# A change to a kernel

A Trainium2 kernel in raw Bass. Each change is traced through the code before it is run; then its result is given, and at the end why.

## The inputs

From the reference program:

~~~python
kernel_name = 'mk_seq_preln_d1_jaxref_r4_8b9ab8'
~~~

The reference program's inputs, by name, type and shape:

~~~text
L0_attn_x: float32 [2, 1024, 512]
L0_attn_Wq: float32 [512, 64]
L0_attn_Wk: float32 [512, 64]
L0_attn_Wv: float32 [512, 128]
L0_attn_Wo: float32 [128, 512]
L0_attn_Wb: float32 [512, 64]
L0_attn_bb: float32 [64]
L0_attn_Wd: float32 [512, 64]
L0_attn_bd: float32 [64]
L0_ffn_w1: float32 [1408, 512]
L0_ffn_w2: float32 [1408, 512]
L0_ffn_w3: float32 [512, 1408]
~~~

## The kernel

This version passes the check below. Parts that the changes do not touch are left out, as marked.

~~~python
import concourse.bass as bass
from concourse import mybir
from contextlib import ExitStack
class Steps:
    def __init__(self):
        self.n = 0
    def next(self):
        self.n += 1
        return self.n
def build_gated_delta_ternary_ffn(nc, x, Wq, Wk, Wv, Wo, Wb, bb, Wd, bd, w1, w2, w3, out):
    f32, f16, u32 = mybir.dt.float32, mybir.dt.float16, mybir.dt.uint32
    ALU, ACT, AX = mybir.AluOpType, mybir.ActivationFunctionType, mybir.AxisListType
    B, T, D = x.shape
    K, V, H = Wq.shape[1], Wv.shape[1], w1.shape[0]
    P = 128
    C = T // P
    DT, HT = D // P, H // P
    G = C // 2
    NL = 7
    FRONT = C
    QUICK = (0, 1, 3)
    GATED = 4
    LN_EPS, Q_EPS = 1e-5, 1e-8
    WN = HT * D
# ... lines 25 to 31 stand in the diff
    QS = 3
    assert B == 2 and 2 * K == P and V == P and DT == 4 and XS * D ** 0.5 < 65504 and XS_FAST * (8 * D) ** 0.5 < 65504 and HS * D < 65504
    x_v = x.rearrange("b (c p) d -> p b c d", p=P)
    out_v = out.rearrange("b (c p) d -> p b c d", p=P)
    wn_v = [w.rearrange("(j p) c -> p j c", p=P) for w in (w1, w2)]
    w3_v = w3.rearrange("(t p) c -> p t c", p=P)
    ctx = ExitStack()
    with ctx:
# ... lines 40 to 46 left out
        XT = DT * 512
        w_nat = sb("w_nat", [P, 3 * WN + XT])
        nat = [w_nat[:, at:at + WN] for at in (0, WN + XT, 2 * WN + XT)]
        w12T, w3T = sb("w12T", [P, 2 * DT, H], f16), sb("w3T", [P, HT, D], f16)
        w_proj = sb("w_proj", [P, 3, DT, P])
        wqk, wbd, wv = (w_proj[:, n, :, :] for n in range(3))
        wo = sb("wo", [P, D])
# ... lines 54 to 61 left out
        xsum = x_wide[:, 0:4 * HP].rearrange("p (n d) -> p n d", n=4)
        xn2_flat = x_wide[:, 4 * HP:8 * HP]
        xs = sb("xs", [P, B, 2, D], f16)
        xnT = sb("xnT", [P, 2, DT, B, P])
# ... lines 66 to 72 left out
        ident16 = ident[:, :].bitcast(f16)
# ... lines 74 to 80 left out
        q12 = sb("q12", [P, QS, 2, D], f16)
        spare = xn[:, 0, :, :].rearrange("p b d -> p (b d)").bitcast(f16).rearrange("p (s d) -> p s d", d=D)
        q3 = spare[:, 0:QS, :]
        xs_odd = xn[:, 0, :, :].rearrange("p b d -> p (b d)").bitcast(f16).rearrange("p (b s d) -> p b s d", b=B, s=2)
        GT = sb("GT", [P, P])
        own = sb("own", [P, 2, P])
# ... lines 87 to 93 stand in the diff
        up = q12[:, :, :, :].rearrange("p q a n -> p (q a n)")[:, 0:4 * 512].bitcast(f32).rearrange("p (s n) -> p s n", s=2)
        hid32 = late[:, 2 * 512:4 * 512].rearrange("p (s n) -> p s n", s=2)
        X_odd = w12T[:, :, H - 4 * P:H].bitcast(f32)
        class Scratch:
            def __init__(self, flat):
                self.sp = flat[:, 0:2 * P].rearrange("p (a n) -> p a n", a=2)
# ... lines 100 to 120 stand in the diff
        pco = [oc[:, b * 512:(b + 1) * 512] for b in range(B)]
        own_at = oc[:, :].rearrange("p (b n) -> p b n", b=B)[:, :, 2 * P:2 * P + 1]
        gt_at = oc[:, :].rearrange("p (b n) -> p b n", b=B)[:, :, P:P + K]
        upd_at = lev[:, 0:P]
        xb_in = [[sem(f"x_in{c}_{b}") for b in range(B)] for c in range(C)]
# ... lines 126 to 143 left out
        ABS = (slice(0, 2), slice(2, 3))
# ... lines 145 to 148 left out
        w12_in = [sem(f"w12_in{n}") for n in range(QS)]
        w3_in = [sem(f"w3_in{n}") for n in range(QS)]
# ... lines 151 to 157 left out
        gate_done, up_done = sem("gate_done"), sem("up_done")
        sig_ready, hid_ready, hi_ready, lo_ready = (sem("sig_ready"), sem("hid_ready"), sem("hi_ready"),
                                                    sem("lo_ready"))
        sums_ready, T_ready = sem("sums_ready"), sem("T_ready")
# ... lines 162 to 185 left out
        def half(b):
            return slice(b * K, (b + 1) * K)
# ... lines 188 to 196 left out
        def factors(c, l):
            n = P // 2 ** (l + 1)
            at = 2 * (2 * P - P // 2 ** l * 2)
            return tmk[:, c % 2, at:at + 4 * n]
        def scratch(c):
            return (scratch_front if c < GATED else scratch_late)[c % 2]
# ... lines 203 to 212 left out
        UNITS = HT + DT
        LAST = (G - 1, DT - 1)
        PE_AFTER = {"levels": (2, 7), "o": (4, 9), "wo": (5, 10)}
        DVE_AFTER = {"chain0": (0, 5), "chain1": (0, 5), "masks": (2, 7), "state": (4, 9),
                     "resid": (5, 11), "norm2": (5, 11), "apply": (6, 12), "xlo": (7, 12)}
        ACT_AFTER = {"gt": (2, 7), "oT": (4, 9), "xhi": (7, 12)}
        POOL_AFTER = {"fetch": (0, 3), "norm2": (6, 11), "xlo": (7, 12)}
        SP_AFTER = {"turn": (7, 12)}
        DOWN = 2 * HT
# ... lines 222 to 230 stand in the diff
                    "xlo": (DOWN, DOWN + 1), "xloS": (None, DOWN + 1), "norm2a": (8.5, 11.5), "norm2b": (9, HT + 1),
                    "apply": (10, DOWN), "sums": (None, DOWN)}
        ACT_FAST = {"gt": (0, None), "oT": (2, 9), "xhiN": (HT, HT + 2), "xhiS": (HT + 1, HT + 2)}
        POOL_FAST = {"fetch": (-1, 0), "sums0": (10, None), "sums1": (11, None), "norm2": (9, HT + 1),
                     "xlo": (HT + 1, None)}
        SP_FAST = {"turn": (HT, HT + 1)}
        def placed(plain, next_fast, fast):
            at = {}
            for g in range(G - 1):
                for s, units in (fast if g in FAST else next_fast if g + 1 in FAST else plain).items():
                    for k, u in enumerate(units):
                        if u is not None:
                            key = (g, u) if u >= 0 else (g - 1, UNITS + u)
                            at.setdefault(key, []).append((s, 2 * g + 2 + k))
            return at
# ... lines 246 to 252 stand in the diff
        W3_AT = {4: (0, 1), 5: (2, 3), 6: (4,), 7: (5, 6), 8: (7, 8), 9: (9, 10)}
# ... lines 254 to 262 stand in the diff
        def xT(g):
            at = WN + g * XT
            return w_nat[:, at:at + XT].bitcast(f16).rearrange("p (s t n) -> p s t n", s=2, t=DT)
        def xT_tile(c, b):
            at = 2 * (c % 2) + b
            return xT(c // 2)[:, :, :, at * P:(at + 1) * P].rearrange("p s t n -> p (s t) n")
        def xn2(b):
            return xn2_flat[:, (1 - b) * D:(2 - b) * D]
        def xT_S(g):
            at = WN + XS_AT[g][0]
            return w_nat[:, at:at + 4 * 2 * HP].bitcast(f16).rearrange("p (n s t m) -> p n s t m", n=4, s=2, t=2)
        def xT_N(g):
            at = WN + XS_AT[g][1]
            return w_nat[:, at:at + 3 * 2 * HP].bitcast(f16).rearrange("p (n s t m) -> p n s t m", n=3, s=2, t=2)
        def A11(b):
            return xn2(b)[:, 0:HP]
        def A12(b):
            return xn2(b)[:, HP:D]
        def is_fast(c):
            return c // 2 in FAST
        def scale_of(c):
            return XS_FAST if is_fast(c) else XS
        def fast_n(g, u):
            return FAST.index(g) * HT + u
# ... lines 287 to 290 left out
        def down_bank(g, n):
            if g in FAST:
                return (pd, bank[1], bank[0], pd, bank[2])[n]
            return bank[(2 * HT + n) % 3]
        def hid_at(g, part, j, m):
            at = (m % 2 * 2 + m // 2 if g in FAST else m) * P
            return hid[:, part, j, at:at + P]
        def tiles(ap):
            return ap.rearrange("p (t n) -> p t n", t=DT)
# ... lines 300 to 305 left out
        def _(sp_):
# ... lines 307 to 310 left out
            def load_w(n, h):
                if n < 2:
                    at = slice(0, 6) if h == 0 else slice(6, HT)
                    sp_.dma_start(nat[n].rearrange("p (j c) -> p j c", j=HT)[:, at, :], wn_v[n][:, at, :]
                                  ).then_inc(w_in[n][h], 16)
                else:
                    at = slice(2 * h, 2 * h + 2)
                    sp_.dma_start(nat[2].rearrange("p (t r) -> p t r", t=DT)[:, at, :], w3_v[:, at, :]
# ... lines 319 to 333 left out
            sp_.dma_start(wo[:, :], Wo).then_inc(wo_in, 16)
# ... lines 335 to 338 left out
            def turn_x(c):
                if is_fast(c):
                    cols = slice(c % 2 * P, (c % 2 + 1) * P)
                    sp_.wait_ge(xlo1_ready, c + 1)
                    sp_.dma_start_transpose(xT_N(c // 2)[:, :, :, :, cols].rearrange("p n s t m -> p (n s t) m"),
                                            flat_N[c % 2]).then_inc(xT_in, 16)
                    sp_.wait_ge(xlo0_ready, c + 1)
                    sp_.dma_start_transpose(xT_S(c // 2)[:, :, :, :, cols].rearrange("p n s t m -> p (n s t) m"),
# ... lines 347 to 352 left out
            def turn_w12(j):
                sp_.wait_ge(quantised12, j + 1)
                sp_.dma_start_transpose(w12T[:, :, j * P:(j + 1) * P],
                                        q12[:, j % QS, :, :].rearrange("p a n -> p (a n)")
                                        ).then_inc(w12_in[j % QS], 16)
            def turn_w3(j):
# ... lines 359 to 361 left out
                sp_.dma_start_transpose(w3T[:, j, :].rearrange("p (t n) -> p t n", t=DT), q3[:, j % QS, :]
                                        ).then_inc(w3_in[j % QS], 16)
            def store_y(g, m):
                if (g, m) == LAST:
                    for h in range(2):
                        cols = slice(h * D // 2, (h + 1) * D // 2)
                        sp_.wait_ge(y_ready, 4 * g + m + 1 + h)
                        sp_.dma_start(out_v[:, m % 2, 2 * g + m // 2, cols],
                                      x_sb[:, m % 2, 2 * g + m // 2, cols]).then_inc(y_stored, 16)
# ... lines 371 to 379 left out
            for g in range(G):
                for u in range(UNITS):
                    if g == 0:
                        for j in W12_AT.get(u, ()):
                            turn_w12(j)
                        for j in W3_AT.get(u, ()):
# ... lines 386 to 390 left out
            sp_.wait_ge(y_stored, 16 * (4 * G + 1))
        @block.gpsimd
        def _(pool):
# ... lines 394 to 428 left out
            def gates(c):
                s = scratch(c)
                pool.wait_ge(z_copied, c + 1)
                pool.wait_ge(bias_in, 64)
                nc.gpsimd.tensor_scalar(s.z_pos, kept(c, 2, 3), bias[:, 1:2], 0.0, ALU.add, ALU.max)
                pool.wait_ge(z_ready, c + 1)
                pool.wait_ge(u_ready, c + 1)
                link(nc.gpsimd.tensor_tensor(s.sp[:, 0, :], s.u_1, s.e_d, ALU.subtract))
                link(nc.gpsimd.tensor_tensor(s.sp[:, 1, :], s.z_pos, s.z_ln, ALU.add))
                link(nc.gpsimd.tensor_tensor(s.sp[:, 1, :], s.sp[:, 1, :], s.sp[:, 0, :], ALU.subtract))
                link(nc.gpsimd.tensor_tensor(kept(c, 2, 3), s.sp[:, 1, :], kept(c, 1, 2), ALU.mult))
                pool.wait_ge(beta_ready, c + 1)
                nc.gpsimd.tensor_tensor(kept(c, 1, 2), kept(c, 0, 1), kept(c, 3, 4),
                                        ALU.mult).then_inc(stored, 1)
            def fetch(c):
                pool.wait_ge(beta_ready, c + 1)
                if c > 1:
                    pool.wait_ge(state_ready, c - 1)
                for l in range(NL):
                    t = (kept(c, 3, 4) if l == 0 else tot_of(c, l)).rearrange("p (n two) -> p n two", two=2)
                    m = factors(c, l).rearrange("p (a n two) -> p a n two", a=2, two=2)
                    prod = nc.gpsimd.tensor_tensor(tot_of(c, l + 1), t[:, :, 0], t[:, :, 1], ALU.mult)
                    if l < NL - 1:
                        prod.then_inc(pool_steps, 1)
                    nc.gpsimd.tensor_copy(m[:, 0, :, 1], t[:, :, 0])
                    turn = nc.gpsimd.tensor_copy(m[:, 1, :, 0], t[:, :, 1])
                    if l < NL - 1:
                        pool.wait_ge(pool_steps, st.next())
                turn.then_inc(factors_ready, 1)
                nc.gpsimd.tensor_tensor(own[:, c % 2, :], kept(c, 0, 1), Gk(c, 0), ALU.mult).then_inc(own_ready, 1)
            def round12(j):
                for n in range(2):
                    at = nat[n][:, j * D:(j + 1) * D]
                    done = nc.gpsimd.tensor_scalar(at, at, inv[:, n:n + 1], ROUND, ALU.mult, ALU.add)
                done.then_inc(pool_rounded12, 1)
            def round3(k):
                t, h = k % DT, k // DT
                at = nat[2][:, t * H + R3_CUT[h]:t * H + R3_CUT[h + 1]]
                nc.gpsimd.tensor_scalar(at, at, inv[:, 2:3], ROUND, ALU.mult, ALU.add).then_inc(pool_rounded3, 1)
            def norm2(c):
                pool.wait_ge(stats2_ready, c + 1)
                rstd(c, C + c, mv2, rs2, scale_of(c)).then_inc(rstd2_ready, 1)
            def attn(s, c):
                if s == "fetch":
                    fetch(c)
                if s == "norm2":
                    norm2(c)
                if s == "sums0":
                    sums0(c)
                if s == "sums1":
                    sums1(c)
                if s == "xlo":
                    xlo(c)
            def xlo(c):
                if c > 1:
                    pool.wait_ge(xT_in, 16 * B * (c - 1))
                if is_fast(c):
                    pool.wait_ge(xhi_ready, B * c + 2)
                    for n in range(4):
                        done = nc.gpsimd.tensor_tensor(split_S[c % 2][:, n, 1, :], xsum[:, n, :],
                                                       split_S[c % 2][:, n, 0, :], ALU.subtract)
                    done.then_inc(xlo0_ready, 1)
                    return
                pool.wait_ge(xhi_ready, B * c + 1)
                nc.gpsimd.tensor_tensor(halves(c)[:, 0, 1, :], xn2(0), halves(c)[:, 0, 0, :],
                                        ALU.subtract).then_inc(xlo0_ready, 1)
            def sums0(c):
                pool.wait_ge(xn2_ready, B * c + 2)
                pool.wait_ge(xhi_ready, B * c)
                pool.wait_ge(xlo0_ready, c)
                pool.wait_ge(tile_T, 2 * C)
                nc.gpsimd.tensor_tensor(xsum[:, 2, :], A11(0), A11(1), ALU.subtract)
                link(nc.gpsimd.tensor_tensor(xsum[:, 0, :], A11(1), A12(1), ALU.add))
            def sums1(c):
                link(nc.gpsimd.tensor_tensor(xsum[:, 1, :], xsum[:, 0, :], A11(0), ALU.subtract))
                nc.gpsimd.tensor_tensor(xsum[:, 3, :], A12(0), xsum[:, 1, :], ALU.subtract).then_inc(sums_ready, 1)
            def hidden_b(g, u):
# ... lines 506 to 510 left out
                nc.gpsimd.tensor_tensor(hid32[:, u % 2, HP:2 * HP], sig[:, u % 2, HP:2 * HP], up[:, u % 2, HP:2 * HP],
                                        ALU.mult).then_inc(pool_hid, 1)
            def hidden_a(g, u):
# ... lines 514 to 516 left out
                nc.gpsimd.tensor_tensor(hid32[:, u % 2, 0:HP], sig[:, u % 2, 0:HP], up[:, u % 2, 0:HP],
# ... lines 518 to 521 left out
            gates(0)
            fetch(0)
            gates(1)
            norm(4)
            fetch(1)
            norm(5)
            norm(6)
            norm2(0)
            norm(7)
            xlo(0)
            xlo(1)
            gates(2)
            fetch(2)
# ... lines 535 to 541 stand in the diff
                    for j in R12_POOL:
                        round12(j)
# ... lines 544 to 575 stand in the diff
            def link(ins):
                ins.then_inc(act_steps, 1)
                act.wait_ge(act_steps, st.next())
            for b in range(B):
                nc.scalar.dma_start(bias[half(b), 0:1], bb.rearrange("(k o) -> k o", o=1)).then_inc(bias_in, 16)
                nc.scalar.dma_start(bias[half(b), 1:2], bd.rearrange("(k o) -> k o", o=1)).then_inc(bias_in, 16)
            nc.scalar.preload_act_table_set("natural_log_exp_and_others")
# ... lines 583 to 620 left out
            def exps(c):
                s = scratch(c)
                act.wait_ge(z_copied, c + 1)
                if c > 1:
                    act.wait_ge(stored, c - 1)
                nc.scalar.activation(s.z_abs, kept(c, 2, 3), ACT.Abs, bias=bias[:, 1:2])
                link(nc.scalar.activation(s.e_b, kept(c, 3, 4), ACT.Exp, scale=-1.0, bias=bias[:, 0:1]))
                link(nc.scalar.activation(s.e_d, s.z_abs, ACT.Exp, scale=-1.0))
                nc.scalar.activation(s.z_ln, s.e_d, ACT.Ln, bias=ones[:, 0:1]).then_inc(z_ready, 1)
            def absum(i):
# ... lines 631 to 635 left out
                nc.scalar.activation(abs_out[k % 2], tiles(nat[n][:, q * SL:(q + 1) * SL]), ACT.Abs,
                                     accum_out=abs_part[:, n, q:q + 1]).then_inc(abs_done, 1)
            def sign12(j):
# ... lines 639 to 642 left out
                if j >= QS:
                    act.wait_ge(w12_in[j % QS], 16 * (j // QS))
                for n in range(2):
                    done = nc.scalar.activation(q12[:, j % QS, n, :], nat[n][:, j * D:(j + 1) * D], ACT.Sign,
                                                bias=unround[:, 0:1])
                done.then_inc(quantised12, 1)
            def sign3(j):
                if j < 5:
                    act.wait_ge(rounded3, DT)
                else:
                    act.wait_ge(pool_rounded3, DT)
                if j == 0:
                    act.wait_ge(xT_in, 16 * B * 2)
                if j >= QS:
                    act.wait_ge(w3_in[j % QS], 16 * (j // QS))
                nc.scalar.activation(tiles(q3[:, j % QS, :]),
                                     nat[2].rearrange("p (t r) -> p t r", t=DT)[:, :, j * P:(j + 1) * P], ACT.Sign,
                                     bias=unround[:, 0:1]).then_inc(quantised3, 1)
            def attn(s, c):
                if s == "gt" and c < C - 1:
                    act.wait_ge(levels_done, c + 1)
                    nc.scalar.activation(GT[:, :].rearrange("p (b n) -> p b n", b=B), gt_at, ACT.Copy).then_inc(gt_ready, 1)
                if s == "oT":
                    act.wait_ge(o_done, c + 1)
                    if c > 0:
                        act.wait_ge(attn_done, c)
                    nc.scalar.activation(oT[:, :, :], oc[:, :].rearrange("p (b n) -> p b n", b=B)[:, :, 0:P],
                                         ACT.Copy).then_inc(oT_ready, 1)
                if s == "xhiN":
                    act.wait_ge(xT_in, 16 * B * (c - 1))
                    act.wait_ge(xn2_ready, B * c + 2)
                    nc.scalar.activation(split_N[c % 2][:, :, 0, :],
# ... lines 675 to 680 stand in the diff
                    if c > 1:
                        act.wait_ge(xT_in, 16 * B * (c - 1))
                    if c == 1:
                        act.wait_ge(tile_T, 2 * 7)
                    if c == 3:
                        for n in range(QS):
                            act.wait_ge(w3_in[n], 16 * len(range(n, HT, QS)))
                    for b in range(B):
                        act.wait_ge(xn2_ready, B * c + b + 1)
                        nc.scalar.activation(halves(c)[:, b, 0, :], xn2(b), ACT.Copy).then_inc(xhi_ready, 1)
# ... lines 691 to 699 left out
            exps(0)
# ... lines 701 to 705 left out
            exps(1)
# ... lines 707 to 709 left out
            exps(2)
            vcopy(2)
            absum(3)
            attn("gt", 0)
# ... lines 714 to 716 left out
            attn("oT", 0)
            evacuate_T(4)
            exps(3)
            absum(2)
            attn("gt", 1)
# ... lines 722 to 726 left out
            attn("oT", 1)
# ... lines 728 to 748 left out
            def group(g):
                for u in range(UNITS):
# ... lines 751 to 756 left out
                    if 1 <= u <= HT:
                        act.wait_ge(hid_ready, g * HT + u)
                        if u == 1 and g > 0:
                            act.wait_ge(down_done, g * DT)
                        nc.scalar.activation(hid[:, 0, u - 1, :], hid32[:, (u - 1) % 2, :],
                                             ACT.Copy).then_inc(hi_ready, 1)
                    for s, c in ACT_AT.get((g, u), ()):
                        attn(s, c)
                    if g == 0:
                        for j in W12_AT.get(u, ()):
# ... lines 767 to 777 stand in the diff
                act.wait_ge(m1_done, n + 1)
                if u > 1:
                    act.wait_ge(up_a_ready, n - 1)
                else:
                    act.wait_ge(y_ready, g * DT - 1 + u)
                nc.scalar.activation(bank_c(u)[:, 0:HP], bank_a(u)[:, 0:HP], ACT.Copy).then_inc(seeded, 1)
            def keep_u2(g, u):
# ... lines 785 to 788 left out
                nc.scalar.activation(u2_kept[:, u % 2, :], bank_a(u)[:, 0:HP], ACT.Copy, scale=HS / XS_FAST
                                     ).then_inc(u2_ready, 1)
            def keep_u3(g, u):
# ... lines 792 to 795 left out
                nc.scalar.activation(u3_kept[:, :], bank_a(u)[:, 0:HP], ACT.Copy, scale=HS / XS_FAST
                                     ).then_inc(u3_ready, 1)
            def sigmoid_a(g, u):
# ... lines 799 to 802 left out
                nc.scalar.activation(sig[:, u % 2, 0:HP], bank_c(u)[:, 0:HP], ACT.Sigmoid,
                                     scale=1.0 / XS_FAST).then_inc(sig_a_ready, 1)
            def sigmoid_b(g, u):
# ... lines 806 to 809 left out
                nc.scalar.activation(sig[:, u % 2, HP:2 * HP], bank_a(u)[:, 0:HP], ACT.Sigmoid,
                                     scale=1.0 / XS_FAST).then_inc(sig_b_ready, 1)
            def hidden_hi(g, u):
                act.wait_ge(pool_hid, 2 * (fast_n(g, u) + 1))
                if u == 0:
                    act.wait_ge(down_done, g * DT)
                nc.scalar.activation(hid[:, 0, u, :], hid32[:, u % 2, :], ACT.Copy).then_inc(hi_ready, 1)
            def fast_group(g):
                for k in range(HT + 1):
# ... lines 819 to 824 left out
                    for s, c in ACT_AT.get((g, k), ()):
                        attn(s, c)
                    if k < HT:
                        keep_u2(g, k)
                    if k > 0:
                        sigmoid_b(g, k - 1)
# ... lines 831 to 839 stand in the diff
                else:
                    group(g)
        @block.vector
        def _(dve):
# ... lines 844 to 871 left out
            def quick_apply(c):
                for b in range(B):
# ... lines 874 to 880 left out
                    nc.vector.tensor_scalar(xn[:, c % 2, b, :], tile(c, b), mv[:, c, b, 0:1], rs[:, c, b:b + 1],
                                            ALU.subtract, ALU.mult).then_inc((xn0_ready, xn1_ready)[b], 1)
# ... lines 883 to 890 left out
            def apply(c):
# ... lines 892 to 894 left out
                nc.vector.tensor_scalar(xn[:, c % 2, 1, :], tile(c, 1), mv[:, c, 1, 0:1], rs[:, c, 1:2],
                                        ALU.subtract, ALU.mult).then_inc(xn1_ready, 1)
            def gates(c):
                s = scratch(c)
                dve.wait_ge(z_ready, c + 1)
                nc.vector.tensor_scalar(s.u_1, s.e_d, 1.0, -1.0, ALU.add, ALU.add).then_inc(u_ready, 1)
                link(nc.vector.tensor_scalar(s.e_b, s.e_b, 1.0, None, ALU.add))
                nc.vector.reciprocal(kept(c, 3, 4), s.e_b).then_inc(beta_ready, 1)
            def absum(i):
                n, q = i // QU, i % QU
                dve.wait_ge(w_in[n][q // 2], 16)
                return nc.vector.tensor_reduce(abs_part[:, n, q:q + 1], nat[n][:, q * SL:(q + 1) * SL], AX.X,
# ... lines 907 to 911 left out
            def steps(which):
                dve.wait_ge(sums_spread, which + 1)
                link(nc.vector.tensor_scalar(gamma[:, ABS[which]], sums_at(which), 1.0 / (H * D), Q_EPS,
# ... lines 915 to 917 left out
            def round12(j):
                for n in range(2):
                    at = nat[n][:, j * D:(j + 1) * D]
                    done = nc.vector.tensor_scalar(at, at, inv[:, n:n + 1], ROUND, ALU.mult, ALU.add)
                done.then_inc(rounded12, 1)
            def round3(k):
                t, h = k % DT, k // DT
                at = nat[2][:, t * H + R3_CUT[h]:t * H + R3_CUT[h + 1]]
                nc.vector.tensor_scalar(at, at, inv[:, 2:3], ROUND, ALU.mult, ALU.add).then_inc(rounded3, 1)
            def chain(c, levels):
                for l in levels:
# ... lines 929 to 937 left out
            def attn(s, c):
                if s == "chain0":
# ... lines 940 to 944 left out
                if s == "chain1":
# ... lines 946 to 969 left out
                if s == "sums":
                    dve.wait_ge(xn2_ready, B * c + 2)
                    dve.wait_ge(xhi_ready, B * c)
                    nc.vector.tensor_tensor(xsum[:, 2, :], A11(0), A11(1), ALU.subtract)
                    link(nc.vector.tensor_tensor(xsum[:, 0, :], A11(1), A12(1), ALU.add))
                    link(nc.vector.tensor_tensor(xsum[:, 1, :], xsum[:, 0, :], A11(0), ALU.subtract))
                    nc.vector.tensor_tensor(xsum[:, 3, :], A12(0), xsum[:, 1, :], ALU.subtract).then_inc(sums_ready, 1)
                if s == "xloS":
                    dve.wait_ge(xhi_ready, B * c + 2)
                    nc.vector.tensor_tensor(split_S[c % 2][:, :, 1, :], xsum[:, :, :], split_S[c % 2][:, :, 0, :],
                                            ALU.subtract).then_inc(xlo0_ready, 1)
                if s in ("masks", "masks0", "masks1", "masks2", "masks3"):
# ... lines 982 to 987 left out
                    for l in {"masks": range(NL), "masks0": (0, 1), "masks1": (2, 3), "masks2": (4, 5), "masks3": (6,)}[s]:
# ... lines 989 to 1000 left out
                if s == "state" and c < C - 1:
# ... lines 1002 to 1010 left out
                if s in ("resid", "resid0", "resid1"):
                    dve.wait_ge(attn_done, c + 1)
                    for b in {"resid": (0, 1), "resid0": (0,), "resid1": (1,)}[s]:
                        done = nc.vector.tensor_tensor(tile(c, b), tile(c, b), wo_bank(c, b)[:, :], ALU.add)
                    if s != "resid0":
                        done.then_inc(resid_ready, 1)
                if s == "norm2":
                    dve.wait_ge(resid_ready, c + 1)
                    statistics(c, stats2, mv2, stats2_ready)
                if s == "apply":
# ... lines 1021 to 1025 left out
                    for b in range(B):
                        nc.vector.tensor_scalar(xn2(b), tile(c, b), mv2[:, c, b, 0:1], rs2[:, c, b:b + 1],
                                                ALU.subtract, ALU.mult).then_inc(xn2_ready, 1)
                if s == "xlo" and is_fast(c):
                    dve.wait_ge(xT_in, 16 * B * (c - 1))
                    dve.wait_ge(xhi_ready, B * c + 1)
                    nc.vector.tensor_tensor(split_N[c % 2][:, :, 1, :],
                                            xn2_flat[:, HP:4 * HP].rearrange("p (n d) -> p n d", n=3),
                                            split_N[c % 2][:, :, 0, :], ALU.subtract).then_inc(xlo1_ready, 1)
                elif s == "xlo":
# ... lines 1036 to 1038 left out
                    nc.vector.tensor_tensor(halves(c)[:, 1, 1, :], xn2(1), halves(c)[:, 1, 0, :],
                                            ALU.subtract).then_inc(xlo1_ready, 1)
# ... lines 1041 to 1051 left out
            gates(0)
            quick_apply(3)
            mean_var(4)
            gates(1)
            attn("chain0", 0)
            attn("chain1", 0)
# ... lines 1058 to 1060 left out
            attn("chain0", 1)
            attn("chain1", 1)
            attn("state", 0)
# ... lines 1064 to 1067 left out
            attn("state", 1)
            mean_var(6)
            attn("norm2", 0)
# ... lines 1071 to 1077 left out
            attn("norm2", 1)
# ... lines 1079 to 1081 left out
            attn("xlo", 0)
            attn("apply", 1)
            evacuate_second(C - 1)
            attn("xlo", 1)
            round12(1)
            gates(2)
# ... lines 1088 to 1090 left out
            round12(3)
            round12(4)
            sum_up(1)
            round12(5)
            round12(6)
# ... lines 1096 to 1110 stand in the diff
                    cols = slice(h * D // 2, (h + 1) * D // 2) if (g, m) == LAST else slice(0, D)
                    dve.wait_ge(down_done, g * DT + m + 1 + h)
                    nc.vector.scalar_tensor_tensor(y[:, cols], down_bank(g, m + h)[:, cols], 1.0 / HS, y[:, cols],
                                                   ALU.mult, ALU.add).then_inc(y_ready, 1)
            def group(g):
                for u in range(UNITS):
                    if u < HT:
                        dve.wait_ge(up_done, g * HT + u + 1)
# ... lines 1119 to 1125 left out
                    if 1 <= u <= HT:
                        dve.wait_ge(hi_ready, g * HT + u)
                        nc.vector.tensor_tensor(hid[:, 1, u - 1, :], hid32[:, (u - 1) % 2, :],
                                                hid[:, 0, u - 1, :], ALU.subtract).then_inc(lo_ready, 1)
# ... lines 1130 to 1138 stand in the diff
                    if g == FAST[0] - 1:
                        for n in T_AT.get(u, ()):
                            weight_sum(n)
                    if g == 0:
                        for j in R12_AT.get(u, ()):
# ... lines 1144 to 1146 left out
                        for k in R3_AT.get(u, ()):
                            round3(k)
            def up_b(g, u):
# ... lines 1150 to 1154 left out
                nc.vector.scalar_tensor_tensor(up[:, u % 2, HP:2 * HP], bank_c(u)[:, 0:HP], HS / XS_FAST,
                                               u3_kept[:, :], ALU.mult, ALU.add).then_inc(up_b_ready, 1)
            def up_a(g, u):
# ... lines 1158 to 1162 left out
                nc.vector.scalar_tensor_tensor(up[:, u % 2, 0:HP], bank_c(u)[:, 0:HP], HS / XS_FAST,
                                               u2_kept[:, u % 2, :], ALU.mult, ALU.add).then_inc(up_a_ready, 1)
            def hidden_lo(g, u):
                dve.wait_ge(hi_ready, g * HT + u + 1)
                nc.vector.tensor_tensor(hid[:, 1, u, :], hid32[:, u % 2, :], hid[:, 0, u, :],
                                        ALU.subtract).then_inc(lo_ready, 1)
            def fast_group(g):
                for k in range(HT + 1):
                    for s, c in DVE_AT.get((g, k), ()):
# ... lines 1172 to 1174 left out
                    for s, c in DVE_AT.get((g, k + 0.5), ()):
# ... lines 1176 to 1178 left out
                    if k > 0:
                        up_a(g, k - 1)
                for s, c in DVE_AT.get((g, HT + 1), ()):
                    attn(s, c)
                hidden_lo(g, HT - 1)
# ... lines 1184 to 1190 stand in the diff
                else:
                    group(g)
        @block.tensor
        def _(pe):
            pe.wait_ge(consts, 1)
            def transposes(c, b):
# ... lines 1197 to 1199 left out
                for t in range(DT):
# ... lines 1201 to 1203 left out
            def project_z(c):
# ... lines 1205 to 1208 left out
                for a, w in enumerate((wqk, wbd)):
                    for t in range(DT):
                        done = nc.tensor.matmul(z_bank(c)[:, a * 256:(a + 1) * 256], w[:, t, :],
                                                turned(c)[:, t, :, :], start=t == 0, stop=t == DT - 1)
                done.then_inc(proj_done, 1)
            def project_v(c, batches=range(B)):
                if c > 0:
                    pe.wait_ge(v_stored, c)
                for b in batches:
                    for t in range(DT):
                        done = nc.tensor.matmul(pd[:, b * V:(b + 1) * V], turned(c)[:, t, b, :], wv[:, t, :],
                                                start=t == 0, stop=t == DT - 1)
# ... lines 1221 to 1227 left out
            def attn(s, c):
                if s == "levels":
# ... lines 1230 to 1273 left out
                if s == "wo":
# ... lines 1275 to 1280 left out
                    for b in range(B):
                        done = nc.tensor.matmul(wo_bank(c, b)[:, :], oT[:, b, :], wo[:, :], start=True, stop=True)
# ... lines 1283 to 1286 left out
            def keep_warm(count):
                for n in range(count):
                    at = n % 4 * 2 * P
                    nc.tensor.matmul(lev[:, at:at + 2 * P], ident16[:, 0:P], ident16[:, 0:2 * P], start=True, stop=True)
# ... lines 1291 to 1307 left out
            attn("levels", 0)
# ... lines 1309 to 1313 left out
            attn("wo", 0)
            attn("levels", 1)
# ... lines 1316 to 1319 left out
            attn("wo", 1)
# ... lines 1321 to 1330 left out
            def bank_free(g, n):
                m = n - 3
                if m < 0:
                    if n < 2 and g > 0:
                        pe.wait_ge(y_ready, g * DT - 1 + n)
# ... lines 1336 to 1338 left out
                else:
                    pe.wait_ge(y_ready, g * DT + m - 2 * HT + 1)
            def group(g):
                pe.wait_ge(xT_in, 64 * g + 64)
                for u in range(UNITS):
                    if u < HT:
                        if g == 0:
                            pe.wait_ge(w12_in[u % QS], 16 * (u // QS + 1))
                        for a in range(2):
# ... lines 1348 to 1351 left out
                            for t in range(DT):
                                for part in range(2):
                                    done = nc.tensor.matmul(
                                        bank[n % 3][:, :], w12T[:, a * DT + t, u * P:(u + 1) * P],
                                        xT(g)[:, part, t, :],
                                        start=t == 0 and part == 0, stop=t == DT - 1 and part == 1)
                            done.then_inc((gate_done, up_done)[a], 1)
                    else:
                        m = u - HT
                        bank_free(g, 2 * HT + m)
                        for n in range(2 * HT):
                            if m == 0:
                                pe.wait_ge((hi_ready, lo_ready)[n // HT], g * HT + n % HT + 1)
                                if g == 0 and n < HT:
                                    pe.wait_ge(w3_in[n % QS], 16 * (n // QS + 1))
                            if m == DT - 1 and n == 2 * HT - 4 and g + 1 in FAST:
# ... lines 1368 to 1370 left out
                    for s, c in PE_AT.get((g, u), ()):
# ... lines 1372 to 1383 left out
            def down_last(g, m):
                for h in range(2):
                    cols = slice(h * D // 2, (h + 1) * D // 2)
                    for n, (part, j) in enumerate(PARTS_IN_TURN):
                        done = nc.tensor.matmul(down_bank(g, m + h)[:, cols], hid_at(g, part, j, m), w3T[:, j, cols],
                                                start=n == 0, stop=n == 2 * HT - 1)
                    done.then_inc(down_done, 1)
            def product(out, weights, u, tokens, first):
                for t in range(2):
                    for part in range(2):
                        done = nc.tensor.matmul(out[:, 0:HP], weights[:, t, u * P:(u + 1) * P], tokens[:, part, t, :],
                                                start=first and t == 0 and part == 0, stop=t == 1 and part == 1, skip_group_check=not first)
                return done
            def product1(g, u):
# ... lines 1398 to 1400 left out
                else:
                    pe.wait_ge(y_ready, g * DT - 2 if u == 0 else g * DT)
# ... lines 1403 to 1405 left out
                product(bank_a(u), gate_w[0], u, xT_N(g)[:, 1, :, :, :], True).then_inc(m1_done, 1)
            def product6(g, u):
                pe.wait_ge(seeded, fast_n(g, u) + 1)
                product(bank_a(u), T2, u, xT_S(g)[:, 1, :, :, :], False).then_inc(m6_done, 1)
            def product2(g, u):
                product(bank_c(u), gate_w[1], u, xT_N(g)[:, 2, :, :, :], False).then_inc(m2_done, 1)
            def product7(g, u):
                pe.wait_ge(u2_ready, fast_n(g, u) + 1)
                product(bank_a(u), T3, u, xT_S(g)[:, 2, :, :, :], False).then_inc(m7_done, 1)
            def product5(g, u):
                pe.wait_ge(sig_a_ready, fast_n(g, u) + 1)
                product(bank_c(u), T1, u, xT_S(g)[:, 0, :, :, :], True).then_inc(m5_done, 1)
            def product4(g, u):
                pe.wait_ge(u3_ready, fast_n(g, u) + 1)
                product(bank_a(u), T4, u, xT_N(g)[:, 0, :, :, :], False).then_inc(m4_done, 1)
            def product3(g, u):
                pe.wait_ge(up_b_ready, fast_n(g, u) + 1)
# ... lines 1423 to 1429 stand in the diff
                        product5(g, k - 1)
                        product4(g, k - 1)
                    product6(g, k)
                    product2(g, k)
# ... lines 1434 to 1436 left out
                    for s, c in PE_AT.get((g, k), ()):
# ... lines 1438 to 1451 left out
                for s, c in PE_AT.get((g, HT), ()):
                    attn(s, c)
                for m in range(1, DT):
                    if m < 3:
                        pe.wait_ge(up_a_ready, fast_n(g, HT - 3 + m) + 1)
                    else:
                        pe.wait_ge(y_ready, g * DT + 1)
# ... lines 1459 to 1461 left out
                    else:
                        for n in range(2 * HT):
                            if m == DT - 1 and n == 2 * HT - 4:
# ... lines 1465 to 1467 left out
                    for s, c in PE_AT.get((g, HT + m), ()):
                        attn(s, c)
            for g in range(G):
                if g in FAST:
# ... lines 1472 to 1494 left out
~~~

## The check

Each version is built for the chip and then run in the instruction-level simulator with its race detector on. The run must end, and the outputs must be finite and agree with the reference within bounds. A version can fail by a data race, a semaphore race, a deadlock, NaN or inf, wrong values, a read of memory that it has not written, or a refusal by the build. The simulator fills memory that was never written with NaN and refuses most reads of bytes that still belong to an earlier tile. The race detector takes semaphore waits and drains, with what follows from them, as order. Queue order serves between TensorE's matmuls and transposes, except in the row-tile case below; on another engine it does not order a compute instruction's write after an earlier compute instruction's read, whatever the distance. It also counts as data races, when nothing orders them, two engines on one PSUM bank and 32-partition quadrant, reads included; two matmuls from different row tiles of one tiling mode into one bank and quadrant; and two Pool instructions in which different Q7 cores both read or both write the same 16 partitions, the cores being counted from each operand's start partition. A wait on an engine's compute instruction covers its earlier compute instructions. Most reads of SBUF or PSUM bytes last written under another tensor's name are refused, padding included.

## Change 1, to the kernel above

~~~diff
--- before.py
+++ after.py
@@ -25,7 +25,7 @@
     QU = 4
     SL = WN // QU
     XS, XS_FAST = 2048.0, 512.0
-    FAST = (2, 3)
+    FAST = (1, 2, 3)
     HP = 2 * P
     HS = 64.0
     ROUND = 1.5 * 2.0 ** 23
@@ -87,7 +87,9 @@
         S = sb("S", [P, V])
         oT = sb("oT", [P, B, P])
         hid = w_nat[:, 0:WN].bitcast(f16).rearrange("p (j s n) -> p s j n", s=2, j=HT)
-        XS_AT = {2: (0, XT + 4 * P * DT), 3: (XT, 3 * XT)}
+        T_END = XT + 3 * H + 3 * HP
+        XS_AT = {1: (T_END + 8 * P, T_END + 8 * P + XT), 2: (0, T_END + 8 * P + XT + 6 * HP),
+                 3: (T_END + 8 * P, T_END + 8 * P + XT)}
         abs_out = [w12T[:, DT * k:DT * k + DT, 2 * P:2 * P + SL // DT] for k in range(2)]
         late = xnT[:, :, :, :, :].rearrange("p a t b n -> p (a t b n)")
         sig = late[:, 0:2 * 512].rearrange("p (s n) -> p s n", s=2)
@@ -100,21 +102,20 @@
                 self.e_b, self.e_d, self.z_abs, self.z_pos, self.z_ln, self.u_1 = (
                     flat[:, n * P:(n + 1) * P] for n in range(2, 8))
         w3T_flat = w3T[:, :, :].rearrange("p a n -> p (a n)").bitcast(f32)
-        nat1_end = nat[1][:, WN - 2 * 8 * P:WN]
         w_proj16 = w_proj[:, :, :, :].rearrange("p a t n -> p (a t n)").bitcast(f16)
         flat_N = [w_proj16[:, n * 6 * HP:(n + 1) * 6 * HP] for n in range(2)]
         flat_S = [xs[:, :, :, :].rearrange("p b s d -> p (b s d)"),
                   xn[:, 0, :, :].rearrange("p b d -> p (b d)").bitcast(f16)]
         split_N = [f.rearrange("p (n s d) -> p n s d", n=3, s=2) for f in flat_N]
         split_S = [f.rearrange("p (n s d) -> p n s d", n=4, s=2) for f in flat_S]
-        T2, T3, T4 = (nat[2][:, n * H:(n + 1) * H].bitcast(f16).rearrange("p (t h) -> p t h", t=2) for n in range(3))
+        T2, T3, T4 = (nat[1][:, n * H:(n + 1) * H].bitcast(f16).rearrange("p (t h) -> p t h", t=2) for n in range(3))
         T1 = w12T[:, DT:DT + 2, :]
         gate_w = [w12T[:, 2 * n:2 * n + 2, :] for n in range(2)]
         up_w = [w12T[:, DT + 2 * n:DT + 2 * n + 2, :] for n in range(2)]
-        u2_kept = nat[2][:, 3 * H:3 * H + 2 * HP].rearrange("p (s n) -> p s n", s=2)
-        u3_kept = nat[2][:, 3 * H + 2 * HP:3 * H + 3 * HP]
+        u2_kept = nat[1][:, 3 * H:3 * H + 2 * HP].rearrange("p (s n) -> p s n", s=2)
+        u3_kept = nat[1][:, 3 * H + 2 * HP:3 * H + 3 * HP]
         scratch_front = [Scratch(w3T_flat[:, 8 * P * n:8 * P * (n + 1)]) for n in range(2)]
-        scratch_late = [Scratch(nat1_end[:, 8 * P * n:8 * P * (n + 1)]) for n in range(2)]
+        scratch_late = [Scratch(w_nat[:, WN + at:WN + at + 8 * P]) for at in (XS_AT[2][1], T_END)]
         bank = [pb(f"ffn{n}") for n in range(3)]
         lev, oc, pd = pb("lev", n=1024), pb("oc", n=1024), pb("pd")
         pab = [lev[:, b * 512:(b + 1) * 512] for b in range(B)]
@@ -222,9 +223,10 @@
         DVE_NEXT_FAST = {k: v for k, v in DVE_AFTER.items() if k != "xlo"}
         DVE_NEXT_FAST |= {"sums": (None, 12), "xlo": (8, 12), "xloS": (None, 12)}
         ACT_NEXT_FAST = {"gt": (2, 7), "oT": (4, 9), "xhiN": (7, 12), "xhiS": (8, 12)}
+        POOL_NEXT_FAST = {"fetch": (0, 3), "norm2": (6, 11), "sums0": (7, None), "sums1": (7, None), "xlo": (7, None)}
         SP_NEXT_FAST = {"turn": (9, 12)}
-        PE_FAST = {"levels": (-2, 5), "o": (1, 8), "wo": (2, 9)}
-        DVE_FAST = {"chain0": (-4, None), "chain1": (-2, None),
+        PE_FAST = {"levels": (-1, 5), "o": (1, 8), "wo": (2, 9)}
+        DVE_FAST = {"chain0": (-2, None), "chain1": (-2, None),
                     "chainA": (None, 2.5), "chainB": (None, 3), "chainC": (None, 3.5), "chainD": (None, 4),
                     "chainE": (None, 4.5), "masks0": (0, 6.5), "masks1": (0, 7), "masks2": (0, 7.5),
                     "masks3": (0, 8), "state": (2, None), "resid0": (5, 10.5), "resid1": (5.5, 11),
@@ -246,7 +248,7 @@
         PE_AT = placed(PE_AFTER, PE_AFTER, PE_FAST)
         DVE_AT = placed(DVE_AFTER, DVE_NEXT_FAST, DVE_FAST)
         ACT_AT = placed(ACT_AFTER, ACT_NEXT_FAST, ACT_FAST)
-        POOL_AT = placed(POOL_AFTER, POOL_AFTER, POOL_FAST)
+        POOL_AT = placed(POOL_AFTER, POOL_NEXT_FAST, POOL_FAST)
         SP_AT = placed(SP_AFTER, SP_NEXT_FAST, SP_FAST)
         W12_FRONT = 3
         W12_AT = {0: (3, 4), 1: (5, 6), 2: (7, 8), 3: (9, 10)}
@@ -254,9 +256,10 @@
         R12_AT = {0: (7,), 1: (8,)}
         R12_POOL, R3_POOL = (9, 10), (4, 5, 6, 7)
         R3_AT = {2: (0, 1), 3: (2, 3)}
-        EXPS_AT = {(0, 11): (4, 5), (0, 13): (6,), (1, 12): (7,)}
-        T_AT = {2: (3,), 3: (2,), 4: (4,), HT + 2: (1,)}
-        GATES_AT = {(0, 11): (4,), (0, 12): (5,), (0, 14): (6,), (1, 13): (7,)}
+        EXPS_AT = {11: (4,), 12: (5,), 13: (6,)}
+        T_AT = {5: (3,), 6: (2,), 8: (4,), 9: (1,), HT + 2: (0,)}
+        GATES_AT = {12: (5,), 13: (6,)}
+        T1_CUT = 7 * P
         R3_CUT = (0, 5 * P, H)
         def tile(c, b):
             return x_sb[:, b, c, :]
@@ -535,7 +538,7 @@
             gates(3)
             for u in range(UNITS):
                 for s, c in POOL_AT.get((0, u), ()):
-                    if (s, c) != ("fetch", 2):
+                    if s != "fetch" or c == 3:
                         attn(s, c)
                 if u == 3:
                     pool.wait_ge(steps_done, 2)
@@ -544,32 +547,23 @@
                     for k in R3_POOL:
                         round3(k)
             gates(4)
-            for g in range(1, FAST[0]):
-                fetch(2 * g + 2)
-                if g == 1:
-                    gates(5)
-                    gates(6)
-                fetch(2 * g + 3)
-                norm2(2 * g + 2)
-                if g + 1 in FAST:
-                    sums0(2 * g + 2)
-                    sums1(2 * g + 2)
-                xlo(2 * g + 2)
-                if g + 2 < G and g + 1 in FAST:
-                    fetch(2 * g + 4)
-                norm2(2 * g + 3)
-                if g + 1 not in FAST:
-                    xlo(2 * g + 3)
-                if g == 1:
-                    gates(7)
+            fetch(4)
+            gates(5)
+            fetch(5)
+            gates(6)
             for g in FAST:
                 for k in range(HT + 2):
                     if k > 1:
                         hidden_a(g, k - 2)
                     for s, c in POOL_AT.get((g, k), ()):
-                        attn(s, c)
+                        if (s, c) != ("fetch", 5):
+                            attn(s, c)
                     if 1 <= k <= HT:
                         hidden_b(g, k - 1)
+                for s, c in POOL_AT.get((g, UNITS - 1), ()):
+                    attn(s, c)
+                if g == 1:
+                    gates(7)
         @block.scalar
         def _(act):
             st = Steps()
@@ -675,6 +669,9 @@
                                          xn2_flat[:, HP:4 * HP].rearrange("p (n d) -> p n d", n=3), ACT.Copy
                                          ).then_inc(xhi_ready, 1)
                 if s == "xhiS":
+                    if c == 3:
+                        for n in range(QS):
+                            act.wait_ge(w3_in[n], 16 * len(range(n, HT, QS)))
                     act.wait_ge(sums_ready, c - 2 * FAST[0] + 1)
                     nc.scalar.activation(split_S[c % 2][:, :, 0, :], xsum[:, :, :], ACT.Copy).then_inc(xhi_ready, 1)
                 if s == "xhi":
@@ -767,11 +764,11 @@
                             sign12(j)
                         for j in W3_AT.get(u, ()):
                             sign3(j)
-                    if (g, u) in ((0, 11), (1, 12)):
+                    if u == 11:
                         nc.scalar.preload_act_table_set("natural_log_exp_and_others")
-                    for c in EXPS_AT.get((g, u), ()):
+                    for c in EXPS_AT.get(u, ()):
                         exps(c)
-                    if (g, u) == (1, 12):
+                    if u == 13:
                         nc.scalar.preload_act_table_set("sigmoid_and_others")
             def seed(g, u):
                 n = fast_n(g, u)
@@ -831,9 +828,14 @@
                     if k < HT:
                         sigmoid_a(g, k)
                 hidden_hi(g, HT - 1)
+                if g == 1:
+                    nc.scalar.preload_act_table_set("natural_log_exp_and_others")
                 for u in range(HT + 1, UNITS):
                     for s, c in ACT_AT.get((g, u), ()):
                         attn(s, c)
+                if g == 1:
+                    exps(7)
+                    nc.scalar.preload_act_table_set("sigmoid_and_others")
             for g in range(G):
                 if g in FAST:
                     fast_group(g)
@@ -1096,15 +1098,20 @@
             gates(3)
             def weight_sum(n):
                 if n == 3:
+                    for q in range(QS):
+                        dve.wait_ge(w12_in[q], 16 * len(range(q, HT, QS)))
                     done = nc.vector.tensor_tensor(T3, up_w[1], up_w[0], ALU.subtract)
                 if n == 2:
                     done = nc.vector.tensor_tensor(T2, T3, gate_w[0], ALU.add)
                 if n == 4:
                     done = nc.vector.tensor_tensor(T4, gate_w[1], T2, ALU.subtract)
-                if n == 1:
-                    done = nc.vector.tensor_tensor(T1, up_w[0], gate_w[0], ALU.subtract)
+                if n < 2:
+                    cols = slice(0, T1_CUT) if n == 1 else slice(T1_CUT, H)
+                    dve.wait_ge(up_done, T1_CUT // P if n == 1 else HT)
+                    done = nc.vector.tensor_tensor(T1[:, :, cols], up_w[0][:, :, cols], gate_w[0][:, :, cols],
+                                                   ALU.subtract)
                 done.then_inc(T_ready, 1)
-                dve.wait_ge(T_ready, {3: 1, 2: 2, 4: 3, 1: 4}[n])
+                dve.wait_ge(T_ready, {3: 1, 2: 2, 4: 3, 1: 4, 0: 5}[n])
             def add_out(g, m):
                 y = tile(2 * g + m // 2, m % 2)
                 for h in range(2 if (g, m) == LAST else 1):
@@ -1130,9 +1137,12 @@
                     if u >= HT:
                         for s, c in DVE_AT.get((g, u), ()):
                             attn(s, c)
+                        if u == HT:
+                            gates(4)
                         add_out(g, u - HT)
-                    for c in GATES_AT.get((g, u), ()):
-                        gates(c)
+                    if u > HT:
+                        for c in GATES_AT.get(u, ()):
+                            gates(c)
                     if u < HT:
                         for s, c in DVE_AT.get((g, u), ()):
                             attn(s, c)
@@ -1184,7 +1194,12 @@
                 for u in range(HT, UNITS):
                     for s, c in DVE_AT.get((g, DOWN + u - HT), ()):
                         attn(s, c)
+                    if u > HT + 1:
+                        for s, c in DVE_AT.get((g, u), ()):
+                            attn(s, c)
                     add_out(g, u - HT)
+                    if (g, u) == (1, HT + 2):
+                        gates(7)
             for g in range(G):
                 if g in FAST:
                     fast_group(g)
@@ -1423,7 +1438,7 @@
                 product(bank_c(u), up_w[1], u, xT_S(g)[:, 3, :, :, :], False).then_inc(m3_done, 1)
             def fast_group(g):
                 if g == FAST[0]:
-                    pe.wait_ge(T_ready, 4)
+                    pe.wait_ge(T_ready, 5)
                 for k in range(HT):
                     if k > 0:
                         product1(g, k)
~~~

### Trace

1. The diff in order.
- `FAST` gains group 1.
- `XS_AT` moves the split-token areas of `w_nat`; `T_END` is new.
- T2..T4, `u2_kept` and `u3_kept` move to `nat[1]`; `scratch_late` moves to two other windows.
- `POOL_NEXT_FAST` is added. `PE_FAST` "levels" and `DVE_FAST` "chain0" change their first offsets.
- `EXPS_AT`, `GATES_AT` and `T_AT` now serve group 0; `T1_CUT` splits T1.
- Pool: the separate loop for group 1 goes; `fetch(4)`, `gates(5)`, `fetch(5)`, `gates(6)` follow group 0, and `gates(7)` follows fast group 1.
- ACT: `xhiS` for c=3 waits `w3_in`; exps and table loads move; `exps(7)` ends group 1.
- DVE: `weight_sum` gains waits and a fifth part, `gates(4)` goes before `add_out`, and the fast tail reads `DVE_AT` at (g, u).
- PE waits `T_ready` 5.

2. Sizes. `W12_AT` ends at j=10, so HT=11, H=1408, UNITS=15, WN=5632, XT=2048, HP=256. `EXPS_AT` ends with chunk 7 in the old text, and FAST was (2, 3), so C=8 and G=4. Offsets from WN: `nat[1]` is 2048..7680 and `nat[2]` is 7680..13312. T2..T4 take 2048..6272, the kept areas 6272..7040, and T_END=7040. S1 and S3 take 8064..10112, N1 and N3 10112..11648, S2 0..2048, N2 11648..13184. All fit, and none overlaps T or the kept areas.

3. Do the sums overwrite rows of `nat[1]` still in use? `weight_sum(3)` first waits all of `w12_in` (64, 64, 48). Each transpose waited `quantised12`, so every `sign12` read is finished. Its producers sit at units up to 3 and the wait at unit 5, so no cycle forms. T1 overwrites `up_w[0]`: columns 0..896 wait `up_done` 7, the rest waits 11. PE has then read those columns. The DVE reads by earlier sums are closed by the chained `T_ready` waits 1 to 5.

4. Does scratch for c=4 collide with `sign3` reads of `nat[2]`? The window is `nat[2]` 3968..4992. e_b, e_d, z_abs and z_ln fall on t=3 blocks j=0, 1, 2 and 4. `sign3(8..10)` wait `w3_in` for turns 0 to 7, each of which followed `quantised3`, so ACT's writes are ordered. Pool's z_pos hits j=3; `xlo(2)` on Pool waited `xhi_ready` 6, raised by ACT at unit 8, after `sign3(3)`. Pool's `sp` hits j=9, 10 and follows `z_ready` 5. Ordered.

5. Does `turn_x(2)` land on unread `nat[2]`? It is at SP unit 9, the unit of `turn_w3(9)` and `(10)`. The order of the two loops within a unit is in left-out lines; nothing printed makes it wrong.

6. Group 0 tail. ACT unit 12 runs `xhiN(3)` and `xhiS(3)`, the latter needing `sums_ready` 3-2+1=2. Pool gives 1 at unit 7, DVE `sums(3)` gives 2 at unit 12. DVE's `apply(3)` at 12 uses `norm2(3)` of Pool unit 11, ahead of `gates(4)`. `exps(6)` needs `stored` 5, from Pool `gates(4)`. No cycle.

7. Run `placed` with the new FAST. It loops g in range(3). For g=0 the next-fast tables give chunks 2, 3. For g=1, now in FAST, the fast tables give chunks 4, 5. For g=2 they give chunks 6, 7. Previously the fast tables placed only chunks 6 and 7. Are there entries that were left None because chunk 7 is the last?

8. Two are. `ACT_FAST = {"gt": (0, None), ...` is untouched, and `DVE_FAST` keeps `"state": (2, None)`. The bodies are guarded by `s == "gt" and c < C - 1` and `s == "state" and c < C - 1`, so for chunk 7 neither is wanted. For chunk 5 both are wanted, but None is skipped by `if u is not None`. With g=1, `gt` is placed at (1,0) for c=4 only, and `state` at (1,2) for c=4 only. The other None entries have partners: chain0/chain1 for odd chunks become chainA..chainE, sums0/sums1 become DVE's "sums", and Pool's "xlo" becomes DVE's "xloS".

9. Could the added calls supply them? Pool's added (g, UNITS-1) lookup gives `fetch(6)` alone. ACT's tail looks up `ACT_AT`, where "gt" for 5 does not exist, then runs `exps(7)`. DVE's new tail lookup reads `DVE_AT`, with no "state" for 5, then `gates(7)`. The printed dictionaries and `placed` have no gap between them. Chunk 5 never gets its GT copy or its state update.

10. Follow the counts. One `gt_ready` increment comes per `gt`: chunks 0 to 4 give 5, chunk 6 gives 6, so 7 is never reached. States 0 to 4 give `state_ready` 5. Pool `fetch(6)` waits c-1=5 and passes. Pool `fetch(7)`, at (2,0), waits 6, which state(5) would have supplied. The only later supplier is state(6), at DVE (2,2). The waits inside "state" are left out. The counters elsewhere go by c+1 (`levels_done, c + 1`); on that pattern state(6) wants `gt_ready` 7 and never runs. Pool then stays at `fetch(7)`, its `hidden_b` of group 2 never arrives, and `hidden_hi` waits on `pool_hid` for ever.

11. Were state(6) to run anyway, chunks 6 and 7 would use a state lacking chunk 5, giving wrong values, so no route leads to a pass. The PE waits for chunk 6 levels and output are also left out; one on state 6 would stop even sooner. The missing placement is certain on every schedule, and the memory moves close. The forecast is a hang on counters that chunk 5 leaves one short, with wrong values as the lesser alternative.

Verdict before the run: it deadlocks (chance of passing: 6 in 100).

### Result

The version deadlocked.

~~~text
DeadlockException: Deadlock detected!
simulate(): machine quiescent with 23 timeline(s) still parked — deadlock:
  Core 0: ACT waits for PE, PE waits for DVE, DVE waits for ACT.
  Core 0: ACT is stuck at I-1595 (EventSemaphore, just before kernel.py:793): m7_done (Sem198) is 8
~~~

## Trying a fix

Steps 8 and 9 name the fault: chunk 5 gets neither "gt" nor "state". ACT sits in `keep_u3` for group 1, unit 8: `m7_done` is 8, 9 is wanted. DVE likely waits for `gt_ready` 6 in "masks3". Both odd slots must be filled.

~~~diff
--- before.py
+++ after.py
@@ -230,8 +230,8 @@
                     "chainA": (None, 2.5), "chainB": (None, 3), "chainC": (None, 3.5), "chainD": (None, 4),
                     "chainE": (None, 4.5), "masks0": (0, 6.5), "masks1": (0, 7), "masks2": (0, 7.5),
-                    "masks3": (0, 8), "state": (2, None), "resid0": (5, 10.5), "resid1": (5.5, 11),
+                    "masks3": (0, 8), "state": (2, 9), "resid0": (5, 10.5), "resid1": (5.5, 11),
                     "xlo": (DOWN, DOWN + 1), "xloS": (None, DOWN + 1), "norm2a": (8.5, 11.5), "norm2b": (9, HT + 1),
                     "apply": (10, DOWN), "sums": (None, DOWN)}
-        ACT_FAST = {"gt": (0, None), "oT": (2, 9), "xhiN": (HT, HT + 2), "xhiS": (HT + 1, HT + 2)}
+        ACT_FAST = {"gt": (0, 6), "oT": (2, 9), "xhiN": (HT, HT + 2), "xhiS": (HT + 1, HT + 2)}
         POOL_FAST = {"fetch": (-1, 0), "sums0": (10, None), "sums1": (11, None), "norm2": (9, HT + 1),
                      "xlo": (HT + 1, None)}
~~~

PE issues levels(5) at unit 5, so ACT copies GT at 6, ahead of the last masks at 8. State(5) at 9 follows o(5) at 8, the same distance as for even chunks. The `c < C - 1` guards skip chunk 7, and `state_ready` reaches 6 for `fetch(7)`. The risks are left-out waits inside "state" and "wo", and a race in the moved memory that the deadlock hid. A pass is somewhat more likely than not. Chance of passing: 68 in 100.

The patched version passed the check.

The run confirms that filling the two slots was enough for a pass; the patched version was not run on a chip. The patch cures the fault: chunk 5's GT copy and state update are now issued, and no part of the change is given up. One run tested both slots together, so neither is proven alone. That DVE waited for `gt_ready` 6 in "masks3" was a guess at left-out lines. No other printed table needs mending.

## Why change 1 failed

A `None` in a table that `placed` reads issues nothing for that chunk. The odd entries of "gt" and "state" could be `None` while group 1 used the next-fast tables, since chunk 7 was then the only chunk for which they dropped the two steps, and the guards `c < C - 1` skip both bodies for it anyway. With group 1 in `FAST` they also drop the steps for chunk 5, which the guards would let through. A chip would be harmed too: the two steps of chunk 5 are absent from its program as well, and the same waits stand in each engine's queue. Not run on a chip.

The trace in hindsight. The forecast of a hang was right, and step 8 decided it. Step 10 puts the stop too late. "Pool then stays at `fetch(7)`" belongs to group 2, but `m7_done` is 8 with `fast_n(1, u)` = u, so ACT stopped in group 1 at u = 8, in a cycle of ACT, PE and DVE. Its "`gt_ready` 7" for state(6) was a guess from a naming pattern, with the body left out. Step 5 rested on left-out loop order. The patched version keeps the moves of steps 2 to 6, so their doubts are settled for the check. Step 11's alternative of wrong values did not arise first.

To carry over. When a schedule table written for the last group is applied to an earlier one, check each `None` in it against guards such as `c < C - 1`: a step harmlessly absent for the last chunk may be needed for the earlier one.
